# A change to a kernel

A Trainium2 kernel in Tile for eight cores. Each change is traced through the code before it is run; then its result is given, and at the end why.

## The inputs

From the reference program:

~~~python
kernel_name = 'mk_adaln_ffn_d1_seqx_r4_30d875'
~~~

The reference program's inputs, by name, type and shape, before any split over the cores:

~~~text
x: bfloat16 [2, 1024, 256]
cond_1024: bfloat16 [2, 256]
L0_cond_weight: bfloat16 [256, 256]
L0_ffn_router_w: bfloat16 [8, 256]
L0_ffn_router_b: bfloat16 [8]
L0_ffn_lang_w: bfloat16 [4, 256]
L0_ffn_lang_b: bfloat16 [4]
L0_ffn_w1: bfloat16 [8, 256, 1024]
L0_ffn_b1: bfloat16 [8, 1024]
L0_ffn_w2: bfloat16 [8, 1024, 256]
L0_ffn_b2: bfloat16 [8, 256]
~~~

## The kernel

This version passes the check below.

~~~python
from concourse import bass, mybir
from concourse.replica_groups import get_cc_xor_peer_info
P = 128
E = 8
J = 6
C = 16 * J
JG = 2
NG = J // JG
CG = 16 * JG
T = 2
D = 256
KD = 2
H = 1024
M = 8
NL = 4
J0 = 4
PARTS = ((1, 4), (4, 8))
PB = (128, 64)
LATE = range(J0 // JG, T * P // CG)
NGA = LATE[-1] + 1
F32 = mybir.dt.float32
BF = mybir.dt.bfloat16
ALU = mybir.AluOpType
ACTF = mybir.ActivationFunctionType
AX = mybir.AxisListType
ET = mybir.EngineType
ALL = ("core_a", "core_b", "hbm")
def input_shard_spec():
    return {
        "x": (None, ALL, None),
        "L0_ffn_w1": (ALL, None, None),
        "L0_ffn_b1": (ALL, None),
        "L0_ffn_w2": (ALL, None, None),
        "L0_ffn_b2": (ALL, None),
    }
def kernel(tc, ins, outs):
    nc = tc.nc
    out = outs[0]
    x = ins["x"]
    cond = ins["cond_1024"]
    W = ins["L0_cond_weight"]
    rw, rb = ins["L0_ffn_router_w"], ins["L0_ffn_router_b"]
    lw, lb = ins["L0_ffn_lang_w"], ins["L0_ffn_lang_b"]
    w1, b1, w2, b2 = ins["L0_ffn_w1"], ins["L0_ffn_b1"], ins["L0_ffn_w2"], ins["L0_ffn_b2"]
    G = [list(range(8))]
    V, A, PE, PL = nc.vector, nc.scalar, nc.tensor, nc.gpsimd
    with tc.sbuf_pool(name="sb", bufs=1) as sb, tc.psum_pool(name="ps", bufs=1) as ps:
        def st(shape, dt, name):
            return sb.tile(shape, dt, name=name)
        def pa(shape, dt):
            return ps.tile(shape, dt, name="pa", tag="pa", bufs=2)
        def pb(shape, dt):
            return ps.tile(shape, dt, name="pb", tag="pb", bufs=5)
        rx = [st([P, E, KD, CG], BF, f"rx{g}") for g in range(NG)]
        rxl = {g: st([P, E, KD, CG], BF, f"rxl{g}") for g in LATE}
        ry = [st([P, JG, D], BF, f"ry{g}") for g in range(NG)]
        ryl = {g: st([P, JG, D], BF, f"ryl{g}") for g in LATE}
        evl = [st([P, E, D], BF, f"evl{t}") for t in range(T)]
        fla = st([2 * E, E, 1], BF, "fla")
        ev = [st([P, E, D], BF, f"ev{t}") for t in range(T)]
        shared = [t[:] for t in rx + ry + ev + [fla]]
        shared_late = [t[:] for t in [*rxl.values()] + [*ryl.values()] + evl]
        engines = {ET.PE, ET.DVE, ET.Activation, ET.SP, ET.Pool}
        with tc.manual_schedule(engines=engines):
          with tc.collective(replica_groups=G, shared_outs=shared, sems=8) as cc:
            sx0, sx12, sy01, sy2, so0, *so1 = cc.sems
            Wn = st([P, KD, D], BF, "Wn")
            nc.sync.dma_start(out=Wn[:], in_=W.rearrange("(k p) o -> p k o", p=P))
            cn = st([T, D], BF, "cn")
            nc.scalar.dma_start(out=cn[:], in_=cond[:, :])
            Rn = st([12, D], BF, "Rn")
            nc.sync.dma_start(out=Rn[4:12, :], in_=rw[:, :])
            xn = st([P, T, D], BF, "xn")
            nc.sync.dma_start(out=xn[:], in_=x.rearrange("b p d -> p b d"))
            nc.sync.dma_start(out=Rn[0:4, :], in_=lw[:, :])
            eps = st([P, 1], F32, "eps")
            V.memset(eps[:], 1e-8)
            warm = st([P, 1], F32, "warm")
            A.activation(out=warm[:], in_=eps[:], func=ACTF.Sqrt)
            ones = st([P, P], BF, "ones")
            V.memset(ones[:], 1.0)
            nines = st([2, P], BF, "nines")
            V.memset(nines[:], 9.0)
            lp = st([P, T, NL + 1], F32, "lp")
            V.memset(lp[:], 0.0)
            ident = st([P, P], BF, "ident")
            V.memset(ident[:], 0.0)
            PL.affine_select(out=ident[:], in_=ident[:], compare_op=ALU.not_equal, fill=1.0, base=0, pattern=[[-1, P]], channel_multiplier=1)
            brow = st([2, 12], BF, "brow")
            V.memset(brow[:], 0.0)
            tie = st([2, E], F32, "tie")
            PL.iota(tie[:], pattern=[[1, E]], base=0, channel_multiplier=0, allow_small_or_imprecise_dtypes=True)
            V.tensor_scalar(out=brow[:, 4:12], in0=tie[:], scalar1=-(2.0 ** -20), scalar2=None, op0=ALU.mult)
            nc.sync.dma_start(out=brow[0:1, 0:4], in_=lb.rearrange("(o n) -> o n", o=1))
            nc.sync.dma_start(out=brow[0:1, 4:12], in_=rb.rearrange("(o n) -> o n", o=1))
            tri = st([P, P], BF, "tri")
            PL.affine_select(out=tri[:], in_=ones[:], compare_op=ALU.is_ge, fill=0.0, base=0, pattern=[[1, P]], channel_multiplier=-1)
            iot = st([P, T * P], BF, "iot")
            PL.iota(iot[:], pattern=[[1, T * P]], base=1, channel_multiplier=0, allow_small_or_imprecise_dtypes=True)
            crow = st([1, E, 16], BF, "crow")
            PL.iota(crow[:], pattern=[[0, E], [1, 16]], base=1, channel_multiplier=0, allow_small_or_imprecise_dtypes=True)
            jrow = st([P, JG * NGA], F32, "jrow")
            PL.iota(jrow[:], pattern=[[16, JG * NGA]], base=0, channel_multiplier=0, allow_small_or_imprecise_dtypes=True)
            lim = st([2 * E, T], F32, "lim")
            V.memset(lim[:, 0:1], 16.0 * J0)
            V.memset(lim[:, 1:2], 16.0 * J)
            sel = st([2 * E, 2, E, 16], BF, "sel")
            V.memset(sel[:], 0.0)
            for q in range(2):
                PL.affine_select(out=sel[:, q], in_=sel[:, q], compare_op=ALU.not_equal, fill=1.0, base=-E * q, pattern=[[-1, E], [0, 16]], channel_multiplier=1)
            w1s = st([P, KD, H], BF, "w1s")
            nc.sync.dma_start(out=w1s[:], in_=w1[0].rearrange("(k p) h -> p k h", p=P))
            b1n = st([M, P], BF, "b1n")
            nc.sync.dma_start(out=b1n[:], in_=b1[0].rearrange("(m p) -> m p", p=P))
            w2s = st([P, M, D], BF, "w2s")
            nc.sync.dma_start(out=w2s[:], in_=w2[0].rearrange("(m p) d -> p m d", p=P))
            b2s = st([P, D], BF, "b2s")
            nc.sync.dma_start(out=b2s[:], in_=b2.broadcast_to([P, D]))
            fill_ps = ps.tile([P, P], F32, name="fill", tag="fill", bufs=1)
            def filler(n):
                for _ in range(n):
                    PE.matmul(fill_ps[:], lhsT=ones[:], rhs=ones[:], start=True, stop=True)
            filler(18)
            pc = pa([P, KD, T], BF)
            for k in range(KD):
                PE.transpose(pc[:, k, :], cn[:, k * P:(k + 1) * P], ident[0:T, 0:T])
            csq = st([P, KD, T], BF, "csq")
            A.activation(out=csq[:], in_=pc[:], func=ACTF.Square, scale=1.0 / 16)
            W2q = st([P, KD, D], BF, "W2q")
            V.tensor_tensor(out=W2q[:], in0=Wn[:], in1=Wn[:], op=ALU.mult)
            ys = st([P, KD, T], F32, "ys")
            V.tensor_scalar(out=ys[:], in0=pc[:], scalar1=1.0 / 16, scalar2=None, op0=ALU.mult)
            pWT = [pb([P, D], BF) for k in range(KD)]
            def wt(oc, ic):
                PE.transpose(pWT[oc][:, ic * P:(ic + 1) * P], Wn[:, ic, oc * P:(oc + 1) * P], ident[:])
            wt(0, 0)
            wt(0, 1)
            pd = pb([P, KD, T], F32)
            for oc in range(KD):
                for ic in range(KD):
                    PE.matmul(pd[:, oc, :], lhsT=W2q[:, ic, oc * P:(oc + 1) * P], rhs=csq[:, ic, :], start=ic == 0, stop=ic == KD - 1)
            wt(1, 0)
            wt(1, 1)
            sq = st([P, KD, T], F32, "sq")
            A.activation(out=sq[:], in_=pd[:], func=ACTF.Sqrt, bias=eps[:, 0:1])
            WT = st([P, KD, D], BF, "WT")
            A.copy(out=WT[:, 1], in_=pWT[1][:])
            Wy = st([P, KD, T, D], BF, "Wy")
            def scaled(eng, k, t):
                eng.tensor_scalar(out=Wy[:, k, t, :], in0=Wn[:, k, :], scalar1=ys[:, k, t:t + 1], scalar2=None, op0=ALU.mult)
            scaled(PL, 0, 0)
            scaled(PL, 1, 0)
            scaled(PL, 0, 1)
            ysB = st([P, KD, T, 12], F32, "ysB")
            V.tensor_copy(out=ysB[:, :, :, 0:4], in_=ys[:].unsqueeze(3).broadcast_to([P, KD, T, 4]))
            V.tensor_scalar(out=ysB[:, :, :, 4:12], in0=ys[:].unsqueeze(3).broadcast_to([P, KD, T, 8]), scalar1=10.0, scalar2=None, op0=ALU.mult)
            V.tensor_copy(out=WT[:, 0], in_=pWT[0][:])
            dcol = st([P, KD, T], F32, "dcol")
            V.reciprocal(out=dcol[:], in_=sq[:])
            pRT = pa([P, KD, 12], BF)
            for k in range(KD):
                PE.transpose(pRT[:, k, :], Rn[:, k * P:(k + 1) * P], ident[0:12, 0:12])
            pxT = pb([P, KD, T, P], BF)
            for t in range(T):
                for k in range(KD):
                    PE.transpose(pxT[:, k, t, :], xn[:, t, k * P:(k + 1) * P], ident[:])
            xT = st([P, KD, T, P], BF, "xT")
            A.copy(out=xT[:], in_=pxT[:])
            A.activation(out=warm[:], in_=xT[:, 0, 0, 0:1], func=ACTF.Exp, scale=0.0)
            filler(3)
            RTb = pRT[:].unsqueeze(2).broadcast_to([P, KD, T, 12])
            dcb = dcol[:].unsqueeze(3).broadcast_to([P, KD, T, 12])
            dRh = st([P, KD, T, 12], BF, "dRh")
            V.tensor_tensor(out=dRh[:], in0=RTb, in1=dcb, op=ALU.mult)
            dRf = st([P, KD, T, 12], F32, "dRf")
            V.tensor_tensor(out=dRf[:], in0=RTb, in1=dcb, op=ALU.mult)
            scaled(V, 1, 1)
            dRl = st([P, KD, T, 12], BF, "dRl")
            V.tensor_tensor(out=dRl[:], in0=dRf[:], in1=dRh[:], op=ALU.subtract)
            dg = st([P, KD, T, P], BF, "dg")
            def diag(t):
                V.tensor_tensor(out=dg[:, :, t], in0=ident[:].unsqueeze(1).broadcast_to([P, KD, P]), in1=dcol[:, :, t:t + 1].broadcast_to([P, KD, P]), op=ALU.mult)
            diag(0)
            pM = pa([P, KD, T, 12], F32)
            for ic in range(KD):
                n = 0
                for part in (dRh, dRl):
                    for oc in range(KD):
                        PE.matmul(pM[:, ic], lhsT=WT[:, oc, ic * P:(ic + 1) * P], rhs=part[:, oc], start=n == 0, stop=n == 3)
                        n += 1
                    if ic == 0 and part is dRh:
                        filler(3)
            Mh = st([P, KD, T, 12], BF, "Mh")
            V.tensor_tensor(out=Mh[:], in0=pM[:], in1=ysB[:], op=ALU.mult)
            Mf = st([P, KD, T, 12], F32, "Mf")
            V.tensor_tensor(out=Mf[:], in0=pM[:], in1=ysB[:], op=ALU.mult)
            Ml = st([P, KD, T, 12], BF, "Ml")
            V.tensor_tensor(out=Ml[:], in0=Mf[:], in1=Mh[:], op=ALU.subtract)
            diag(1)
            pL = pa([P, T, 12], F32)
            PE.matmul(pL[:], lhsT=ones[0:2, :], rhs=brow[:].unsqueeze(1).broadcast_to([2, T, 12]), start=True, stop=False)
            PE.matmul(pL[:, :, 4:12], lhsT=nines[:], rhs=brow[:, 4:12].unsqueeze(1).broadcast_to([2, T, E]), start=False, stop=False)
            filler(1)
            pdr = [pb([P, D], F32) for t in range(T)]
            ph = [pb([P, D], F32) for t in range(T)]
            def d_matmul(t):
                for k in range(KD):
                    PE.matmul(pdr[t][:, k * P:(k + 1) * P], lhsT=ones[:], rhs=dg[:, k, t, :], start=True, stop=True)
            def h0_matmul(t):
                for k in range(KD):
                    PE.matmul(ph[t][:], lhsT=xT[:, k, t, :], rhs=Wy[:, k, t, :], start=k == 0, stop=k == 1)
            def logits(part):
                for t in range(T):
                    for k in range(KD):
                        PE.matmul(pL[:, t, :], lhsT=xT[:, k, t, :], rhs=part[:, k, t, :], start=False, stop=part is Ml and t == 1 and k == 1)
            drow = st([P, T, D], F32, "drow")
            d_matmul(0)
            A.copy(out=drow[:, 0, :], in_=pdr[0][:])
            filler(1)
            logits(Mh)
            filler(2)
            logits(Ml)
            h0_matmul(0)
            filler(8)
            d_matmul(1)
            pmisc = pa([P, 16], F32)
            PE.matmul(pmisc[:, 0:1], lhsT=crow[:].rearrange("p e c -> p (e c)"), rhs=ones[0:1, 0:1], start=True, stop=True)
            PE.matmul(pmisc[:, 8:16], lhsT=b1n[:], rhs=ident[0:M, 0:M], start=True, stop=True)
            h0_matmul(1)
            filler(3)
            h0 = st([P, T, D], BF, "h0")
            def h0_evac(t):
                V.tensor_tensor(out=h0[:, t, :], in0=ph[t][:], in1=drow[:, t, :], op=ALU.mult)
            nmx = st([P, T], F32, "nmx")
            V.tensor_reduce(out=nmx[:], in_=pL[:, :, 0:4], axis=AX.X, op=ALU.max, negate=True)
            for t in range(T):
                A.activation(out=lp[:, t, 0:4], in_=pL[:, t, 0:4], func=ACTF.Exp, bias=nmx[:, t:t + 1])
            A.copy(out=drow[:, 1, :], in_=pdr[1][:])
            misc = st([P, 16], F32, "misc")
            A.copy(out=misc[:, 0:1], in_=pmisc[:, 0:1])
            A.copy(out=misc[:, 8:16], in_=pmisc[:, 8:16])
            cst = st([P, JG * NGA], F32, "cst")
            PL.tensor_scalar(out=cst[:], in0=jrow[:], scalar1=misc[:, 0:1], scalar2=None, op0=ALU.add)
            h0_evac(0)
            A.activation(out=warm[:], in_=lp[:, 1, 0:1], func=ACTF.Gelu)
            ew = st([P, T, 4], F32, "ew")
            V.tensor_tensor(out=ew[:], in0=lp[:, :, 0:4], in1=lp[:, :, 1:5], op=ALU.add)
            sl = st([P, T], F32, "sl")
            V.tensor_reduce(out=sl[:], in_=lp[:, :, 0:4], axis=AX.X, op=ALU.add)
            rl = st([P, T, E], F32, "rl")
            for t in range(T):
                V.scalar_tensor_tensor(
                    out=rl[:, t, :].rearrange("p (a i) -> p a i", a=2),
                    in0=pL[:, t, 4:12].rearrange("p (a i) -> p a i", a=2), scalar=sl[:, t:t + 1],
                    in1=ew[:, t, :].unsqueeze(1).broadcast_to([P, 2, 4]), op0=ALU.mult, op1=ALU.add)
            mx = st([P, T, 8], F32, "mx")
            for t in range(T):
                V.max(out=mx[:, t, :], in_=rl[:, t, :])
            mask = st([P, T, E], BF, "mask")
            V.tensor_tensor(out=mask[:], in0=rl[:], in1=mx[:, :, 1:2].broadcast_to([P, T, E]), op=ALU.is_ge)
            rs = st([P, T], F32, "rs")
            V.reciprocal(out=rs[:], in_=sl[:])
            h0_evac(1)
            z = st([P, T], F32, "z")
            PL.tensor_tensor(out=z[:].unsqueeze(2), in0=mx[:, :, 0:1], in1=mx[:, :, 1:2], op=ALU.subtract)
            PL.tensor_tensor(out=z[:], in0=z[:], in1=rs[:], op=ALU.mult)
            th = st([P, T], F32, "th")
            A.activation(out=th[:], in_=z[:], func=ACTF.Tanh, scale=0.05)
            hm = st([P, T, E], F32, "hm")
            PL.tensor_scalar(out=hm[:], in0=mask[:], scalar1=0.5, scalar2=None, op0=ALU.mult)
            filler(2)
            pp = pa([P, T, E], F32)
            PE.matmul(pp[:, 0, :], lhsT=tri[:], rhs=mask[:, 0, :], start=True, stop=True)
            PE.matmul(pp[:, 1, :], lhsT=ones[:], rhs=mask[:, 0, :], start=True, stop=False)
            PE.matmul(pp[:, 1, :], lhsT=tri[:], rhs=mask[:, 1, :], start=False, stop=True)
            pos = st([P, T, E, 2], BF, "pos")
            V.tensor_tensor(out=pos[:], in0=pp[:].unsqueeze(3).broadcast_to([P, T, E, 2]), in1=mask[:].unsqueeze(3).broadcast_to([P, T, E, 2]), op=ALU.mult)
            filler(6)
            Dm = [st([P, T, E, CG], BF, f"Dm{g}") for g in range(NG)]
            def tiles(g):
                return range(T) if g * JG < J0 else range(1, T)
            def one_hot(g):
                for t in tiles(g):
                    V.tensor_tensor(
                        out=Dm[g][:, t].rearrange("p e (c r) -> p e c r", r=2),
                        in0=iot[:, g * CG:(g + 1) * CG].rearrange("p (c r) -> p c r", r=2).unsqueeze(1).broadcast_to([P, E, CG // 2, 2]),
                        in1=pos[:, t].unsqueeze(2).broadcast_to([P, E, CG // 2, 2]), op=ALU.is_equal)
            snd = [st([P, E, KD, CG], BF, f"snd{g}") for g in range(NG)]
            pD = {}
            def dispatch(g):
                for k in range(KD):
                    pD[g, k] = pb([P, E, CG], F32)
                for t in tiles(g):
                    for k in range(KD):
                        PE.matmul(pD[g, k][:], lhsT=h0[:, t, k * P:(k + 1) * P], rhs=Dm[g][:, t], start=t == tiles(g)[0], stop=t == 1)
            def send_x(g):
                V.tensor_copy(out=snd[g][:, :, 0, :], in_=pD[g, 0][:])
                A.copy(out=snd[g][:, :, 1, :], in_=pD[g, 1][:])
                n = cc.remote_dma_broadcast_einops(rx[g][:], snd[g][:], remote_sem=sx12 if g else sx0, rearrange="R P S k c -> S P R k c")
                if g == 0:
                    cc.wait_inc(sx0, n, acquire=[rx[0][:]])
                elif g == NG - 1:
                    cc.wait_inc(sx12, n * (NG - 1), acquire=[r[:] for r in rx[1:]])
            gm = st([P, T, E], F32, "gm")
            pg = st([P, T, 2 * E], BF, "pg")
            one_hot(0)
            V.tensor_tensor(out=gm[:], in0=rl[:], in1=mx[:, :, 0:1].broadcast_to([P, T, E]), op=ALU.is_ge)
            PL.tensor_tensor(out=gm[:], in0=gm[:], in1=hm[:], op=ALU.subtract)
            PL.tensor_tensor(out=gm[:], in0=gm[:], in1=th[:].unsqueeze(2).broadcast_to([P, T, E]), op=ALU.mult)
            PL.tensor_tensor(out=pg[:, :, E:2 * E], in0=gm[:], in1=hm[:], op=ALU.add)
            A.copy(out=pg[:, :, 0:E], in_=pos[:, :, :, 0])
            dispatch(0)
            one_hot(1)
            dispatch(1)
            send_x(0)
            ppg = pa([2 * E, T, P], BF)
            for t in range(T):
                PE.transpose(ppg[:, t, :], pg[:, t, :], ident[:])
            one_hot(2)
            dispatch(2)
            send_x(1)
            pgT = st([2 * E, T, P], BF, "pgT")
            posB = st([P, T, P], BF, "posB")
            gateB = st([P, T, P], BF, "gateB")
            St = st([P, J, T, P], BF, "St")
            A.copy(out=pgT[:], in_=ppg[:])
            send_x(2)
            filler(4)
            ppb = [pa([P, T, P], F32) for q in range(2)]
            for q in range(2):
                PE.matmul(ppb[q][:], lhsT=sel[:, q].rearrange("p e c -> p (e c)"), rhs=pgT[:], start=True, stop=True)
            V.tensor_copy(out=posB[:], in_=ppb[0][:])
            V.tensor_copy(out=gateB[:], in_=ppb[1][:])
            top = st([2 * E, T], F32, "top")
            over = st([2 * E, T], F32, "over")
            flag = st([2 * E, 1], BF, "flag")
            anyf = st([2 * E, 1], BF, "anyf")
            flagi = st([1, 1], mybir.dt.int32, "flagi")
            def send_flag():
                V.tensor_reduce(out=top[:], in_=pgT[:], axis=AX.X, op=ALU.max)
                V.tensor_tensor(out=over[:], in0=top[:], in1=lim[:], op=ALU.is_gt)
                V.tensor_tensor(out=flag[:], in0=over[:, 0:1], in1=over[:, 1:2], op=ALU.max)
                cc.remote_dma_broadcast_einops(fla[:], flag[:], remote_sem=sy01, repeat="R p f -> S p R f")
            def sum_flags():
                V.tensor_reduce(out=anyf[:], in_=fla[:, :, 0], axis=AX.X, op=ALU.max)
                pf = pa([1, 1], F32)
                PE.matmul(pf[:], lhsT=anyf[:], rhs=ones[0:2 * E, 0:1], start=True, stop=True)
                V.tensor_copy(out=flagi[:], in_=pf[:])
            def smat(j):
                t0 = 0 if j < J0 else 1
                V.scalar_tensor_tensor(out=St[:, j, t0:], in0=posB[:, t0:], scalar=cst[:, j:j + 1], in1=gateB[:, t0:], op0=ALU.is_equal, op1=ALU.mult)
            h1 = [st([P, M, JG, E, 16], BF, f"h1{g}") for g in range(NG)]
            y = [st([P, JG, D], BF, f"y{g}") for g in range(NG)]
            def mm1(g, m):
                p1 = pb([P, E, CG], F32)
                for k in range(KD):
                    PE.matmul(p1[:], lhsT=w1s[:, k, m * P:(m + 1) * P], rhs=rx[g][:, :, k, :], start=k == 0, stop=k == 1)
                A.activation(out=h1[g][:, m].rearrange("p j s c -> p s j c"), in_=p1[:].rearrange("p s (j c) -> p s j c", c=16), func=ACTF.Gelu, bias=misc[:, 8 + m:9 + m])
            def mm2_part(g, j, p2, m0, m1):
                p2 = pb([P, D], F32) if p2 is None else p2
                for m in range(m0, m1):
                    PE.matmul(p2[:], lhsT=h1[g][:, m, j], rhs=w2s[:, m, :], start=m == 0, stop=m == M - 1)
                if m1 == M:
                    V.tensor_tensor(out=y[g][:, j, :], in0=p2[:], in1=b2s[:], op=ALU.add)
                return p2
            def mm2(g, j):
                mm2_part(g, j, None, 0, M)
            def send_y(g):
                n = cc.remote_dma_broadcast_einops(ry[g][:], y[g][:], remote_sem=sy01 if g < NG - 1 else sy2, rearrange="R (S c) j d -> S (R c) j d")
                if g == NG - 2:
                    cc.wait_inc(sy01, n * NG, acquire=[fla[:]] + [r[:] for r in ry[:NG - 1]])
                elif g == NG - 1:
                    cc.wait_inc(sy2, n, acquire=[ry[g][:]])
            osb = [st([P, D], BF, f"osb{t}") for t in range(T)]
            tiles_last = (J0 // JG - 1, NG - 1)
            def combine(po, t, g, c0, c1):
                for j in range(JG):
                    PE.matmul(po[:], lhsT=St[:, g * JG + j, t, :], rhs=ry[g][:, j, c0:c1], start=t == 0 and g == j == 0, stop=g == tiles_last[t] and j == JG - 1)
            def store(eng, t, p0, p1, a, b):
                eng.dma_start(out=out[t, a * P:b * P, :].rearrange("(r p) d -> p r d", p=P)[p0:p1], in_=ev[t][p0:p1, a:b, :])
            def send_o(t):
                n = PB[t]
                for arm in tc.SwitchCoreId([ET.Pool, ET.SP, ET.Activation], n=512):
                    rank = arm.logical % E
                    peers = [get_cc_xor_peer_info(arm.logical - rank + r, r, node_id_4=arm.node_id_4) for r in range(1, E)]
                    if rank:
                        to = peers[rank - 1]
                        q = [q for q, (a, b) in enumerate(PARTS) if a <= rank < b][0]
                        cc.remote_dma(ev[t][0:n, rank, :], osb[t][0:n, :], remote_sem=so1[q] if t else so0, pid=to.peer_pid, routing_id=to.peer_routing_id, dma_engine_mask=to.peer_dma_mask)
                    if n < P and rank:
                        cc.remote_dma_broadcast_einops(ev[t][n:, :, :], osb[t][n:, :], remote_sem=so1[-1], repeat="R P d -> S P R d")
                    if rank == 0:
                        nc.sync.dma_start(out=out[t, 0:P, :], in_=osb[t][:])
                        for q, (a, b) in enumerate(PARTS if t else ((1, E),)):
                            cc.wait_inc(so1[q] if t else so0, sum(p.peer_dma_mask.bit_count() for p in peers[a - 1:b - 1]), acquire=[ev[t][0:n, a:b, :]])
                            store(nc.scalar if t and q else nc.sync, t, 0, n, a, b)
                    if n < P:
                        cc.wait_inc(so1[-1], 2 * (E - 1), acquire=[ev[t][n:, 1:, :]])
                        if rank == 0:
                            store(nc.sync, t, n, P, 1, E)
            for m in range(8):
                mm1(0, m)
            for m in range(3):
                mm1(1, m)
            mm2(0, 0)
            smat(0)
            smat(1)
            send_flag()
            for m in range(3, 6):
                mm1(1, m)
            mm2(0, 1)
            send_y(0)
            smat(2)
            smat(3)
            for m in range(6, 8):
                mm1(1, m)
            mm1(2, 0)
            mm1(2, 1)
            mm2(1, 0)
            mm2(1, 1)
            send_y(1)
            smat(4)
            smat(5)
            for m in range(2, 8):
                mm1(2, m)
            p2 = mm2_part(2, 0, None, 0, 2)
            po = pa([P, D], F32)
            combine(po, 0, 0, 0, D)
            combine(po, 0, 1, 0, D)
            V.tensor_tensor(out=osb[0][:], in0=po[:], in1=xn[:, 0, :], op=ALU.add)
            send_o(0)
            mm2_part(2, 0, p2, 2, M)
            mm2(2, 1)
            send_y(2)
            sum_flags()
            half = [pb([P, P], F32) for c in range(2)]
            for c in range(2):
                PE.matmul(half[c][:], lhsT=ident[:], rhs=xn[:, 1, c * P:(c + 1) * P], start=True, stop=False)
                for g in range(NG - 1):
                    combine(half[c], 1, g, c * P, (c + 1) * P)
            for c in range(2):
                combine(half[c], 1, NG - 1, c * P, (c + 1) * P)
            V.tensor_copy(out=osb[1][:, 0:P], in_=half[0][:])
            A.copy(out=osb[1][:, P:], in_=half[1][:])
            send_o(1)
          late = nc.values_load(flagi[0:1, 0:1], engines=[*engines], min_val=0, max_val=2 * E)
          with tc.If(late > 0):
              with tc.collective(replica_groups=G, shared_outs=shared_late, sems=3) as cc:
                lx, ly, lo = cc.sems
                Dl = st([P, T, E, CG], BF, "Dl")
                Sl = st([P, JG * NGA, T, P], BF, "Sl")
                def tiles_late(g):
                    return range(1) if g < NG else range(T)
                for g in LATE:
                    for t in tiles_late(g):
                        V.tensor_tensor(
                            out=Dl[:, t].rearrange("p e (c r) -> p e c r", r=2),
                            in0=iot[:, g * CG:(g + 1) * CG].rearrange("p (c r) -> p c r", r=2).unsqueeze(1).broadcast_to([P, E, CG // 2, 2]),
                            in1=pos[:, t].unsqueeze(2).broadcast_to([P, E, CG // 2, 2]), op=ALU.is_equal)
                    sndl = st([P, E, KD, CG], BF, f"sndl{g}")
                    for k in range(KD):
                        pl = pb([P, E, CG], F32)
                        for t in tiles_late(g):
                            PE.matmul(pl[:], lhsT=h0[:, t, k * P:(k + 1) * P], rhs=Dl[:, t], start=t == 0, stop=t == tiles_late(g)[-1])
                        V.tensor_copy(out=sndl[:, :, k, :], in_=pl[:])
                    n = cc.remote_dma_broadcast_einops(rxl[g][:], sndl[:], remote_sem=lx, rearrange="R P S k c -> S P R k c")
                    for j in range(g * JG, (g + 1) * JG):
                        for t in tiles_late(g):
                            V.scalar_tensor_tensor(out=Sl[:, j, t], in0=posB[:, t], scalar=cst[:, j:j + 1], in1=gateB[:, t], op0=ALU.is_equal, op1=ALU.mult)
                cc.wait_inc(lx, n * len(LATE), acquire=[rxl[g][:] for g in LATE])
                for g in LATE:
                    hl = st([P, M, JG, E, 16], BF, f"hl{g}")
                    yl = st([P, JG, D], BF, f"yl{g}")
                    for m in range(M):
                        p1 = pb([P, E, CG], F32)
                        for k in range(KD):
                            PE.matmul(p1[:], lhsT=w1s[:, k, m * P:(m + 1) * P], rhs=rxl[g][:, :, k, :], start=k == 0, stop=k == 1)
                        A.activation(out=hl[:, m].rearrange("p j s c -> p s j c"), in_=p1[:].rearrange("p s (j c) -> p s j c", c=16), func=ACTF.Gelu, bias=misc[:, 8 + m:9 + m])
                    for j in range(JG):
                        p2 = pb([P, D], F32)
                        for m in range(M):
                            PE.matmul(p2[:], lhsT=hl[:, m, j], rhs=w2s[:, m, :], start=m == 0, stop=m == M - 1)
                        V.tensor_tensor(out=yl[:, j, :], in0=p2[:], in1=b2s[:], op=ALU.add)
                    n = cc.remote_dma_broadcast_einops(ryl[g][:], yl[:], remote_sem=ly, rearrange="R (S c) j d -> S (R c) j d")
                cc.wait_inc(ly, n * len(LATE), acquire=[ryl[g][:] for g in LATE])
                for t in range(T):
                    mine = [(g, j) for g in LATE for j in range(JG) if t in tiles_late(g)]
                    pl = pa([P, D], F32)
                    for g, j in mine:
                        PE.matmul(pl[:], lhsT=Sl[:, g * JG + j, t, :], rhs=ryl[g][:, j, :], start=(g, j) == mine[0], stop=(g, j) == mine[-1])
                    ol = st([P, D], BF, f"ol{t}")
                    V.tensor_tensor(out=ol[:], in0=pl[:], in1=osb[t][:], op=ALU.add)
                    n = cc.remote_dma_broadcast_einops(evl[t][:], ol[:], remote_sem=lo, repeat="R P d -> S P R d")
                cc.wait_inc(lo, n * T, acquire=[e[:] for e in evl])
                for t in range(T):
                    nc.sync.dma_start(out=out[t].rearrange("(r p) d -> p r d", p=P), in_=evl[t][:])
~~~

## The check

Each version is built for the chip and then run in the instruction-level simulator with its race detector on. The run must end, and the outputs must be finite and agree with the reference within bounds. A version can fail by a data race, a semaphore race, a deadlock, NaN or inf, wrong values, a read of memory that it has not written, or a refusal by the build. The simulator fills memory that was never written with NaN and refuses most reads of bytes that still belong to an earlier tile. Tile gives a tile its slot at its first write; tiles of one tag take their slots in the order in which the code first writes them, while other ready work may be reordered; a deadlock over slots is found when the kernel is built. The race detector takes semaphore waits and drains, with what follows from them, as order. Queue order serves between TensorE's matmuls and transposes, except in the row-tile case below; on another engine it does not order a compute instruction's write after an earlier compute instruction's read, whatever the distance. It also counts as data races, when nothing orders them, two engines on one PSUM bank and 32-partition quadrant, reads included; two matmuls from different row tiles of one tiling mode into one bank and quadrant; and two Pool instructions in which different Q7 cores both read or both write the same 16 partitions, the cores being counted from each operand's start partition. A wait on an engine's compute instruction covers its earlier compute instructions. Most reads of SBUF or PSUM bytes last written under another tensor's name are refused, padding included.

## Change 1, to the kernel above

~~~diff
--- before.py
+++ after.py
@@ -70,13 +70,15 @@
             nc.scalar.dma_start(out=cn[:], in_=cond[:, :])
             Rn = st([12, D], BF, "Rn")
             nc.sync.dma_start(out=Rn[4:12, :], in_=rw[:, :])
+            nc.sync.dma_start(out=Rn[0:4, :], in_=lw[:, :])
             xn = st([P, T, D], BF, "xn")
             nc.sync.dma_start(out=xn[:], in_=x.rearrange("b p d -> p b d"))
-            nc.sync.dma_start(out=Rn[0:4, :], in_=lw[:, :])
             eps = st([P, 1], F32, "eps")
-            V.memset(eps[:], 1e-8)
+            V.memset(eps[:], 0.0)
+            mhalf = st([P, KD, T], F32, "mhalf")
+            V.memset(mhalf[:], -0.5)
             warm = st([P, 1], F32, "warm")
-            A.activation(out=warm[:], in_=eps[:], func=ACTF.Sqrt)
+            A.activation(out=warm[:], in_=eps[:], func=ACTF.Exp)
             ones = st([P, P], BF, "ones")
             V.memset(ones[:], 1.0)
             nines = st([2, P], BF, "nines")
@@ -135,46 +137,44 @@
                 PE.transpose(pWT[oc][:, ic * P:(ic + 1) * P], Wn[:, ic, oc * P:(oc + 1) * P], ident[:])
             wt(0, 0)
             wt(0, 1)
+            wt(1, 0)
             pd = pb([P, KD, T], F32)
             for oc in range(KD):
                 for ic in range(KD):
                     PE.matmul(pd[:, oc, :], lhsT=W2q[:, ic, oc * P:(oc + 1) * P], rhs=csq[:, ic, :], start=ic == 0, stop=ic == KD - 1)
-            wt(1, 0)
             wt(1, 1)
-            sq = st([P, KD, T], F32, "sq")
-            A.activation(out=sq[:], in_=pd[:], func=ACTF.Sqrt, bias=eps[:, 0:1])
+            pRT = pa([P, KD, 12], BF)
+            for k in range(KD):
+                PE.transpose(pRT[:, k, :], Rn[:, k * P:(k + 1) * P], ident[0:12, 0:12])
             WT = st([P, KD, D], BF, "WT")
+            A.copy(out=WT[:, 0], in_=pWT[0][:])
             A.copy(out=WT[:, 1], in_=pWT[1][:])
+            vcol = st([P, KD, T], F32, "vcol")
+            V.tensor_scalar(out=vcol[:], in0=pd[:], scalar1=1e-8, scalar2=None, op0=ALU.add)
+            dcol = st([P, KD, T], F32, "dcol")
+            PL.tensor_tensor(out=dcol[:], in0=vcol[:], in1=mhalf[:], op=ALU.pow)
+            ysB = st([P, KD, T, 12], F32, "ysB")
+            PL.tensor_copy(out=ysB[:, :, :, 0:4], in_=ys[:].unsqueeze(3).broadcast_to([P, KD, T, 4]))
+            PL.tensor_scalar(out=ysB[:, :, :, 4:12], in0=ys[:].unsqueeze(3).broadcast_to([P, KD, T, 8]), scalar1=10.0, scalar2=None, op0=ALU.mult)
             Wy = st([P, KD, T, D], BF, "Wy")
             def scaled(eng, k, t):
                 eng.tensor_scalar(out=Wy[:, k, t, :], in0=Wn[:, k, :], scalar1=ys[:, k, t:t + 1], scalar2=None, op0=ALU.mult)
             scaled(PL, 0, 0)
             scaled(PL, 1, 0)
             scaled(PL, 0, 1)
-            ysB = st([P, KD, T, 12], F32, "ysB")
-            V.tensor_copy(out=ysB[:, :, :, 0:4], in_=ys[:].unsqueeze(3).broadcast_to([P, KD, T, 4]))
-            V.tensor_scalar(out=ysB[:, :, :, 4:12], in0=ys[:].unsqueeze(3).broadcast_to([P, KD, T, 8]), scalar1=10.0, scalar2=None, op0=ALU.mult)
-            V.tensor_copy(out=WT[:, 0], in_=pWT[0][:])
-            dcol = st([P, KD, T], F32, "dcol")
-            V.reciprocal(out=dcol[:], in_=sq[:])
-            pRT = pa([P, KD, 12], BF)
-            for k in range(KD):
-                PE.transpose(pRT[:, k, :], Rn[:, k * P:(k + 1) * P], ident[0:12, 0:12])
-            pxT = pb([P, KD, T, P], BF)
+            pxT = [pb([P, KD, P], BF) for t in range(T)]
+            xT = [st([P, KD, P], BF, f"xT{t}") for t in range(T)]
             for t in range(T):
                 for k in range(KD):
-                    PE.transpose(pxT[:, k, t, :], xn[:, t, k * P:(k + 1) * P], ident[:])
-            xT = st([P, KD, T, P], BF, "xT")
-            A.copy(out=xT[:], in_=pxT[:])
-            A.activation(out=warm[:], in_=xT[:, 0, 0, 0:1], func=ACTF.Exp, scale=0.0)
-            filler(3)
+                    PE.transpose(pxT[t][:, k, :], xn[:, t, k * P:(k + 1) * P], ident[:])
+                A.copy(out=xT[t][:], in_=pxT[t][:])
+            filler(1)
             RTb = pRT[:].unsqueeze(2).broadcast_to([P, KD, T, 12])
             dcb = dcol[:].unsqueeze(3).broadcast_to([P, KD, T, 12])
             dRh = st([P, KD, T, 12], BF, "dRh")
             V.tensor_tensor(out=dRh[:], in0=RTb, in1=dcb, op=ALU.mult)
             dRf = st([P, KD, T, 12], F32, "dRf")
             V.tensor_tensor(out=dRf[:], in0=RTb, in1=dcb, op=ALU.mult)
-            scaled(V, 1, 1)
             dRl = st([P, KD, T, 12], BF, "dRl")
             V.tensor_tensor(out=dRl[:], in0=dRf[:], in1=dRh[:], op=ALU.subtract)
             dg = st([P, KD, T, P], BF, "dg")
@@ -197,6 +197,7 @@
             Ml = st([P, KD, T, 12], BF, "Ml")
             V.tensor_tensor(out=Ml[:], in0=Mf[:], in1=Mh[:], op=ALU.subtract)
             diag(1)
+            scaled(V, 1, 1)
             pL = pa([P, T, 12], F32)
             PE.matmul(pL[:], lhsT=ones[0:2, :], rhs=brow[:].unsqueeze(1).broadcast_to([2, T, 12]), start=True, stop=False)
             PE.matmul(pL[:, :, 4:12], lhsT=nines[:], rhs=brow[:, 4:12].unsqueeze(1).broadcast_to([2, T, E]), start=False, stop=False)
@@ -208,11 +209,11 @@
                     PE.matmul(pdr[t][:, k * P:(k + 1) * P], lhsT=ones[:], rhs=dg[:, k, t, :], start=True, stop=True)
             def h0_matmul(t):
                 for k in range(KD):
-                    PE.matmul(ph[t][:], lhsT=xT[:, k, t, :], rhs=Wy[:, k, t, :], start=k == 0, stop=k == 1)
+                    PE.matmul(ph[t][:], lhsT=xT[t][:, k, :], rhs=Wy[:, k, t, :], start=k == 0, stop=k == 1)
             def logits(part):
                 for t in range(T):
                     for k in range(KD):
-                        PE.matmul(pL[:, t, :], lhsT=xT[:, k, t, :], rhs=part[:, k, t, :], start=False, stop=part is Ml and t == 1 and k == 1)
+                        PE.matmul(pL[:, t, :], lhsT=xT[t][:, k, :], rhs=part[:, k, t, :], start=False, stop=part is Ml and t == 1 and k == 1)
             drow = st([P, T, D], F32, "drow")
             d_matmul(0)
             A.copy(out=drow[:, 0, :], in_=pdr[0][:])
~~~

### Trace

1. The hunks, in order.
 - DMA hunk: the `Rn[0:4, :]` load moves ahead of the `xn` load on the sync queue.
 - Constants: `eps` is filled with 0.0, `mhalf` [128,2,2] F32 is new, and the first `warm` activation becomes Exp.
 - PE order: `wt(1, 0)` precedes the `pd` matmuls, and the `pRT` transposes (tag pa) move up to follow `wt(1, 1)`.
 - ScalarE: it copies both halves of `WT`; `sq` and its Sqrt are gone.
 - Demodulation: `vcol` on VectorE, then `dcol` by `ALU.pow` on Pool; the reciprocal is gone.
 - `ysB` moves from VectorE to Pool.
 - `pxT` becomes two pb tiles and `xT` two SBUF tiles; the second `warm` Exp goes; `filler(3)` becomes `filler(1)`.
 - `scaled(V, 1, 1)` moves after `diag(1)`, and two helpers index `xT[t][:, k, :]`.

2. DMA hunk. `Rn[4:12, :]` and `Rn[0:4, :]` are disjoint partitions, and both are first read at `PE.transpose(pRT[:, k, :], Rn[:, k * P:(k + 1) * P], ident[0:12, 0:12])`. All 12 rows are written by those two loads under the name Rn. Queue order between the loads carries no data dependence; Tile's waits on their completions order the read.

3. Does anything still need `eps` to be 1e-8? Its former second reader was the Sqrt `bias=eps[:, 0:1]`, which is removed. The remaining reader is the warm activation, giving Exp(0)=1, finite. The 1e-8 is now the immediate in `V.tensor_scalar(out=vcol[:], in0=pd[:], scalar1=1e-8, ...)`. `warm` is next written by the Gelu warm-up and never reaches an output.

4. Are any removed names still read? `sq` was read only by the reciprocal, which is gone. The old 4-D `xT` was read by `h0_matmul`, `logits` and the second warm Exp; the first two now use `xT[t][:, k, :]` and the third is removed. The late branch reads `h0`, `posB`, `gateB`, `osb`, `misc` and `cst`, none of them renamed. `scaled` is defined after `ysB` now, yet before its first call `scaled(PL, 0, 0)`.

5. Tag pa, two slots. First writes: `pc`, `pRT`, `pM`, `pL`, `pmisc`, `pp`. The order is the same as before. `pM` takes the slot of `pc`, whose readers are `csq` and `ys`, both issued earlier. `pL` takes the slot of `pRT`, whose last reader is `dRf`; VectorE reaches `dRf` after `dcol`, before anything needing `pL`. Nothing waits backward.

6. Tag pb, five slots. First writes now: pWT0 (slot 0), pWT1 (1), pd (2), pxT0 (3), pxT1 (4). Sixth is `pdr[0]`: it needs a freed slot, and pWT0 is released by `A.copy(out=WT[:, 0], in_=pWT[0][:])`. Then `ph[0]`, `pdr[1]` and `ph[1]` need freed slots: pWT1 is released by the next ScalarE copy, pd by `vcol`, pxT0 by the `xT[0]` copy. Then `pD[0,0]` can take pxT1 and `pD[0,1]` can take `pdr[0]`, read by `drow[:, 0, :]`. `pD[1,0]` and `pD[1,1]` can take `ph[0]` and `pdr[1]`, whose readers `h0_evac(0)` and the second `drow` copy precede `dispatch(1)` in code. `pD[2,0]` can take `ph[1]`, and `pD[2,1]` can take `pD[0,0]`, read in `send_x(0)`, which precedes `dispatch(2)`. From there each tile can again take the slot of the one five places back, as it could with one fewer tile in front. Every release is earlier in the code.

7. Could engine queues form a cycle? PE: wt(0,*), wt(1,0), pd, wt(1,1), pRT, pxT0, pxT1, filler, pM. ScalarE: csq, WT0, WT1, xT0, xT1. VectorE: W2q, ys, vcol, dRh. Pool: dcol, ysB, three `scaled`. `pd` needs csq and W2q; vcol needs pd; dcol needs vcol; dRh needs dcol and pRT; pM needs dRh and WT. PE issues pRT and both pxT before pM without needing dcol. No arrow returns.

8. PSUM bank sharing. In the old layout one bank held both batches of `pxT`; now `A.copy(out=xT[t][:], in_=pxT[t][:])` runs inside the t loop while PE writes the other tile. Is that a bank conflict? PSUM tiles are padded to a bank, so pxT0 and pxT1 occupy slots 3 and 4, different banks. Each bank gets its copy after both of its k transposes. VectorE reading pd (bank 2) beside ScalarE reading pWT1 (bank 1) is also disjoint.

9. bf16 transpose outputs. The Trainium skill's PSUM page warns that transposes of 2-byte elements write pairs as words. `pxT[t][:, k, :]` starts at 0 or 256 bytes with 128 elements; `pRT[:, k, :]` starts at 0 or 24 bytes with 12. All even, aligned runs. These transposes clear the bank's bits, but nothing accumulates there. In `pd`, the oc=0 group closes before oc=1 starts; inserting `wt(1, 0)` ahead of them touches another bank.

10. New operands. `vcol` reads one PSUM input and writes F32 SBUF, legal for VectorE. Pool's `dcol`, `ysB` and `mhalf` operands are all SBUF, which respects the skill's rule that GpSimd has no PSUM access. Shapes agree: vcol, mhalf, dcol are [128,2,2]. `ysB[:, :, :, 0:4]` and `4:12` cover all 12 columns before `Mh`. Is `ALU.pow` admitted in a Pool tensor_tensor? The Trainium skill does not say, so this stays a residual refusal risk; no printed line contradicts it.

11. Pool neighbours. `dcol`, the two `ysB` writes and the `scaled` calls read vcol, mhalf, ys, Wn, all produced by VectorE or DMA, so no Pool instruction reads another's output here. All operands start at partition 0, so each Q7 core keeps its own 16 partitions. The consumers on VectorE and PE are cross-engine and get Tile's semaphores.

12. Values. `pd` is a sum of products of squares, so nonnegative; adding 1e-8 makes the base positive, and power -0.5 is finite. It equals 1/sqrt(pd+1e-8), the same quantity the bias, Sqrt and reciprocal formed. `ysB` keeps factors 1 and 10. `WT[:, 0]` is the same bf16 copy on another engine. Top-two routing depends on rounding, but a direct F32 power is no coarser than a table Sqrt followed by a reciprocal.

13. `scaled(V, 1, 1)` after `diag(1)`: it writes `Wy[:, 1, 1, :]`, disjoint from Pool's three slices, and is first read by `h0_matmul(1)`, issued later. The VectorE inputs Wn and ys both start in quadrant 0. SBUF growth is one or two tiny tiles.

14. Weighing. No slot, bank, semaphore or value fault was found. The riskiest new access is Pool's `dcol` reading `vcol`, closed by the explicit earlier `V.tensor_scalar(out=vcol[:], in0=pd[:], ...)` under the same name; the pow opcode's legality on Pool is the remaining uncertainty, with a refusal the next likeliest result. The forecast is that the version passes.

Verdict before the run: it passes the check (chance of passing: 88 in 100).

### Result

The version passed the check.

## Why change 1 passed

A near version read memory that it had not written, or went out of bounds:

~~~text
concourse.bass_interp.WorkerFailure: Worker process crashed during simulation: 1 (exit code 1), 2 (exit code 1), 3 (exit code 1), 4 (exit code 1), 5 (exit code 1), 6 (exit code 1), 7 (exit code 1), 8 (exit code 1)
Worker 1 raised RuntimeError: Attempt to read data for sbuf tensor Wy_240 (id: 59) accessed memory that's uninitialized
(The other workers' errors are in this exception's `raised`, and on stderr.)
~~~

From that version to this one:

~~~diff
--- before.py
+++ after.py
@@ -198,4 +198,5 @@
             V.tensor_tensor(out=Ml[:], in0=Mf[:], in1=Mh[:], op=ALU.subtract)
             diag(1)
+            scaled(V, 1, 1)
             pL = pa([P, T, 12], F32)
             PE.matmul(pL[:], lhsT=ones[0:2, :], rhs=brow[:].unsqueeze(1).broadcast_to([2, T, 12]), start=True, stop=False)
@@ -232,5 +233,4 @@
             def h0_evac(t):
                 V.tensor_tensor(out=h0[:, t, :], in0=ph[t][:], in1=drow[:, t, :], op=ALU.mult)
-            scaled(V, 1, 1)
             nmx = st([P, T], F32, "nmx")
             V.tensor_reduce(out=nmx[:], in_=pL[:, :, 0:4], axis=AX.X, op=ALU.max, negate=True)
~~~

The most fragile edit is the later `scaled(V, 1, 1)`. It alone writes `Wy[:, 1, 1, :]`; Pool's three `scaled` calls fill the other slices. The reader is `h0_matmul(1)`, whose k=1 trip takes `rhs=Wy[:, k, t, :]`. In this version the call stands right after `diag(1)`, before `h0_matmul(0)` and `h0_matmul(1)` are traced, so Tile sees write then read and orders VectorE before TensorE.

The near version put the same call after `def h0_evac(t)`, behind `h0_matmul(1)`. The matmul then read a slice that no earlier line had written, and the run reported `Wy_240` as "uninitialized". The message prints only the tensor name, but the place of this call is all that differs between the two versions, so the slice is the one with k=1, t=1. The rule comes from the check and the message: a read such as this matmul's needs a write of those bytes earlier in the code. Tile adds waits for traced dependencies; it cannot turn a later write into the earlier read's producer.

The split `pxT` holds too: two of five pb slots, each in its own bank, each read by its copy after both transposes.

The trace in hindsight. The forecast was right. Step 13 decided it: `scaled(V, 1, 1)` writes `Wy[:, 1, 1, :]`, "first read by `h0_matmul(1)`, issued later". The near version's failure confirms it. Step 14 nevertheless ranked Pool's `dcol` as the riskiest access, while the demonstrated break was `Wy`. The slot counts of steps 5 and 6, the offsets 256 and 24 bytes and the copy order hold on recount. Step 12's "no coarser than a table Sqrt" is a guess; the pass shows only that the values stay within the bounds. The build and simulator accepted `ALU.pow` on Pool, which settles step 10's doubt for the check; on a chip it is not run.

To carry over. When a change delays a write that fills one slice of a tile, list every reader of that slice and confirm that the write's call, not only its helper's definition, still precedes the first reading call in the code.
